# A change to a kernel

A Trainium2 kernel in raw Bass. Each change is traced through the code before it is run; then its result is given, and at the end why.

## The inputs

The reference program's inputs, by name, type and shape:

~~~text
L0_attn_x: float32 [16, 256, 128]
L0_attn_gamma_in: float32 [128]
L0_attn_Wq: float32 [128, 1024]
L0_attn_Wk: float32 [128, 1024]
L0_attn_Wv: float32 [128, 1024]
L0_attn_gnn_w: float32 [2, 64, 64]
L0_attn_gnn_b: float32 [2, 64]
L0_attn_lin_w: float32 [64, 64]
L0_attn_lin_b: float32 [64]
L0_attn_Wo: float32 [1024, 128]
L0_attn_gamma_out: float32 [128]
L0_ffn_norm_weight: float32 [128]
L0_ffn_router_weight: float32 [8, 128]
L0_ffn_gate_up_weight: float32 [8, 704, 128]
L0_ffn_down_weight: float32 [8, 128, 352]
L0_ffn_residual_alpha: float32 []
~~~

## The kernel

This version passes the check below. Parts that the changes do not touch are left out, as marked.

~~~python
# ... lines 1 to 3 stand in the diff
P = 128
BATCHES, TOKENS, DIM = 16, 256, 128
HEADS, DHEAD = 16, 64
PAIRS = HEADS // 2
DOUBLES = PAIRS // 2
TILES = TOKENS // P
HD = HEADS * DHEAD
ALL = BATCHES * TOKENS
EXPERTS, HID = 8, 352
CHOICES = 2
SIDE = TILES * CHOICES
EARLY = BATCHES - 2
ROOM = BATCHES * TILES
FIRST = EARLY * SIDE - EXPERTS
STEPS = BATCHES * SIDE + EXPERTS - 1
DONE = EARLY * SIDE + EXPERTS - 1
BINS = 2 * EXPERTS
RING = 8
CHUNK = 4
CHUNKS_OUT = BATCHES * TILES // CHUNK
CHUNKS_DONE = EARLY * TILES // CHUNK
ROWS = ALL * CHOICES
# ... lines 26 to 31 stand in the diff
EPS_LN, EPS_RMS = 1e-5, 1e-6
MASKED = -3.0e38
SCALE = DHEAD ** -0.5
f32, f32r, bf16, u32 = mybir.dt.float32, mybir.dt.float32r, mybir.dt.bfloat16, mybir.dt.uint32
ALU = mybir.AluOpType
ACT = mybir.ActivationFunctionType
X = mybir.AxisListType.X
assert SLOT_ROWS % (CLEAR * P) == 0 and RING % 2 == 0
class Signal:
    def __init__(self, sem, per):
        self.sem, self.per = sem, per
    def wait(self, engine, turn, k):
        engine.wait_ge(self.sem, turn * self.per + k)
def build_program(nc, x, wq, wk, wv, wvT, gnn_w, gnn_b, lin_wT, lin_b, wo, gamma_in, gamma_out,
                  norm_w, routerT, guT, downT, alpha, slots, pairs, out):
    ctx = ExitStack()
    attn = ExitStack()
    def sb(name, shape, dt=f32, where=ctx):
        return where.enter_context(nc.sbuf_tensor(name, shape, dt))
    def sem(name):
        return ctx.enter_context(nc.semaphore(name))
    with ctx:
        bank = [ctx.enter_context(nc.psum_tensor(f"bank{i}", [P, 512], f32)) for i in range(8)]
        x_all = sb("x_all", [P, BATCHES * TILES, DIM])
# ... lines 56 to 61 stand in the diff
        warm = sb("warm", [P, 1])
        rtT = sb("rtT", [P, EXPERTS])
        alph = sb("alph", [P, 1])
        lb = sb("lb", [P, 1])
        gin = sb("gin", [P, 1])
        yb = sb("yb", [P, 1])
        yT = sb("yT", [P, TOKENS])
# ... lines 69 to 74 left out
        z4 = sb("z4", [P, SIDE, ROW])
# ... lines 76 to 81 left out
        gap = sb("gap", [P, TILES])
        ratio = sb("ratio", [P, TILES])
# ... lines 84 to 86 left out
        eq_bf = sb("eq_bf", [P, SIDE + 1, EXPERTS], bf16)
# ... lines 88 to 91 left out
        place = sb("place", [P, SIDE, EXPERTS])
        pre_sb = sb("pre_sb", [P, SIDE + 1, EXPERTS])
        row_f = sb("row_f", [P, SIDE])
        row_now = sb("row_now", [P, SIDE], u32)
# ... lines 96 to 110 left out
        bin_tiles = sb("bin_tiles", [P, BINS])
        bin_start = sb("bin_start", [P, BINS + 1])
        bin_end = sb("bin_end", [P, BINS])
        bin_gap = sb("bin_gap", [P, BINS])
        bin_next = sb("bin_next", [P, BINS])
        step_f = sb("step_f", [P, 2, STEPS])
        step_expert = sb("step_expert", [P, STEPS], u32)
# ... lines 118 to 123 stand in the diff
        raw = at("raw", [P, 3, HD])
        wvt = at("wvt", [P, PAIRS, P])
        linT = at("linT", [P, P])
        maskf = at("maskf", [P, 2, 2, DHEAD], bf16)
        before_f = at("before_f", [P, P])
        w_hi = at("w_hi", [P, 2, HD], f32r)
        w_lo = at("w_lo", [P, 2, HD], f32r)
# ... lines 131 to 137 left out
        gt0 = at("gt0", [P, PAIRS, 2, TOKENS])
        gt1 = at("gt1", [P, PAIRS, 2, P])
        gvT = at("gvT", [P, 4, TOKENS])
        vT = at("vT", [P, PAIRS, TOKENS])
        aT = at("aT", [P, PAIRS, TOKENS])
# ... lines 143 to 148 left out
        wo_sb = at("wo_sb", [P, PAIRS, P])
# ... lines 150 to 153 left out
        lwo = at("lwo", [P, PAIRS, P])
# ... lines 155 to 170 left out
        raw_gu = sb("raw_gu", [P, 2, 2 * HID])
        dn = sb("dn", [P, EXPERTS, NC, DIM])
        gu_hi = sb("gu_hi", [P, EXPERTS, 2 * HID], f32r)
        ssg = sb("ssg", [P, 2, HID])
# ... lines 175 to 185 left out
        w_gu = [sem(f"w_gu{i}") for i in range(2)]
# ... lines 187 to 198 left out
        s_qk, a_qk = Signal(sem("s_qk"), PAIRS), Signal(sem("a_qk"), PAIRS)
        s_s = Signal(sem("s_s"), PAIRS)
        d_max = Signal(sem("d_max"), 2 * PAIRS)
        a_exp = Signal(sem("a_exp"), 2 * PAIRS)
        d_e = Signal(sem("d_e"), PAIRS)
        d_w = Signal(sem("d_w"), PAIRS)
        p_deg = Signal(sem("p_deg"), PAIRS)
        p_g = Signal(sem("p_g"), PAIRS)
        s_t, a_gt = Signal(sem("s_t"), PAIRS), Signal(sem("a_gt"), PAIRS)
        s_vt, a_vt = Signal(sem("s_vt"), 4), Signal(sem("a_vt"), 4)
        a_d = Signal(sem("a_d"), PAIRS)
        d_d = Signal(sem("d_d"), PAIRS)
        s_deg = Signal(sem("s_deg"), PAIRS)
        d_a = Signal(sem("d_a"), PAIRS)
# ... lines 213 to 216 left out
        a_f2, s_og = Signal(sem("a_f2"), DOUBLES), Signal(sem("s_og"), PAIRS)
# ... lines 218 to 222 left out
        s_lg, a_ratio = Signal(sem("s_lg"), 1), Signal(sem("a_ratio"), 1)
        d_ch = Signal(sem("d_ch"), 11)
        s_pre = Signal(sem("s_pre"), 1)
        d_pl = Signal(sem("d_pl"), 5)
        z_free = Signal(sem("z_free"), 16 * SIDE)
        w_clear, d_tab, d_pre, d_zt = sem("w_clear"), sem("d_tab"), sem("d_pre"), sem("d_zt")
        w_zin = [sem(f"w_zin{i}") for i in range(RING)]
        w_row = [sem(f"w_row{i}") for i in range(RING)]
        w_got = [sem(f"w_got{i}") for i in range(CHUNKS_OUT)]
        d_sum, p_sum, d_part, p_part = sem("d_sum"), sem("p_sum"), sem("d_part"), sem("p_part")
        s_tz, a_zh, d_zlo = Signal(sem("s_tz"), 1), Signal(sem("a_zh"), 1), Signal(sem("d_zlo"), 1)
# ... lines 234 to 240 stand in the diff
            return bass.ds(b * TILES, TILES)
        SMALL_ALL = 12 * 16
        FOLD_ALL = 6 * 16
        POWERS = (3, 9, 13)
        NORMED = 14
        GAP, ONE_HOT = 3, 7
        TABLE_FIRST, TABLE_REST = 16, 38
        LOGITS, PLACES = slice(0, TILES * EXPERTS), slice(0, (SIDE + 1) * EXPERTS)
        AUX_Z, AUX_LOGITS, AUX_PLACES = slice(P, 3 * P), slice(3 * P, 3 * P + TILES * EXPERTS), \
            slice(3 * P + TILES * EXPERTS, 3 * P + TILES * EXPERTS + (SIDE + 1) * EXPERTS)
# ... lines 251 to 265 left out
        def _(sp):
            xv = x.rearrange("(t p) d -> p t d", p=P)
            sp.dma_start(x_all[:, 0:TILES, :], xv[:, 0:TILES, :]).then_inc(w_x0, 16)
            sp.dma_start(raw[:, 0, :], wq).then_inc(w_raw[0], 16)
            sp.dma_start(raw[:, 1, :], wk).then_inc(w_raw[1], 16)
            sp.dma_start(gin[:, :], gamma_in).then_inc(w_gin, 16)
            sp.dma_start(raw[:, 2, :], wv).then_inc(w_raw[2], 16)
            sp.dma_start(wo_sb[:, :, :], wo.rearrange("(g p) d -> p g d", p=P)).then_inc(w_fold, 16)
            sp.dma_start(wvt[:, :, :], wvT.rearrange("(g p) d -> p g d", p=P)).then_inc(w_fold, 16)
            sp.wait_ge(k_pads, 1)
            for h in range(2):
                at_ = slice(h * DHEAD, (h + 1) * DHEAD)
                sp.dma_start(linT[at_, at_], lin_wT).then_inc(w_fold, 16)
                sp.dma_start(lb[at_, :], lin_b).then_inc(w_fold, 16)
            for h in range(2):
                at_ = slice(h * DHEAD, (h + 1) * DHEAD)
                for l in range(2):
                    sp.dma_start(gw[at_, l, at_], gnn_w[l]).then_inc(w_small, 16)
                    sp.dma_start(gb[at_, l:l + 1], gnn_b[l:l + 1, :].rearrange("o d -> d o")).then_inc(w_small, 16)
            for dst, src in ((normw[:, :], norm_w), (rtT[:, :], routerT),
                             (gout[:, :], gamma_out.to_broadcast([P, DIM])),
                             (alph[:, :], alpha.to_broadcast([P, 1]))):
                sp.dma_start(dst, src).then_inc(w_small, 16)
            sp.dma_start(x_all[:, TILES:, :], xv[:, TILES:, :]).then_inc(w_x, 16)
            sp.wait_ge(k_consts, 1)
            for r in range(0, SLOT_ROWS, CLEAR * P):
                sp.dma_start(slots[r:r + CLEAR * P, :].rearrange("(p r) d -> p (r d)", p=P),
                             zero[:, :]).then_inc(w_clear, 16)
            sp.wait_ge(k_low, 2)
            sp.wait_ge(k_vlow, 2)
            sp.wait_ge(k_casts, 2)
# ... lines 297 to 305 stand in the diff
            def fetch(k):
                t = slice(k * CHUNK, (k + 1) * CHUNK)
                sp.dma_start(got[:, t, :, :], pv[:, t, :, :]).then_inc(w_got[k], 16)
            def store(k):
                if k in BY_POOL:
                    sp.wait_ge(p_sum, BY_POOL.index(k) + 1)
                else:
                    sp.wait_ge(d_sum, sum(i not in BY_POOL for i in range(k)) + 1)
                t = slice(k * CHUNK, (k + 1) * CHUNK)
                sp.dma_start(ov[:, t, :], x_all[:, t, :]).then_inc(w_out, 16)
            def all_rows(j):
                for slot in range(RING):
                    sp.wait_ge(w_row[slot], 16 * used_before(j, slot))
            def load(j, row):
                if j >= RING:
                    sp.wait_ge(w_row[j % RING], 16 * (j // RING))
                sp.dma_start(zin[:, j % RING, :], slots[bass.ds(row, P), :]).then_inc(w_zin[j % RING], 16)
# ... lines 323 to 328 stand in the diff
                    z_free.wait(sp, BATCHES, 0)
                if j % RING == 0:
                    n = min(RING, STEPS - j)
                    sp.load(load_reg[:n], step_row[0:1, j:j + n])
                    rows = [sp.snap(r, min_val=0, max_val=SLOT_ROWS - P) for r in load_reg[:n]]
                load(j, rows[j % RING])
# ... lines 335 to 338 left out
                store(k)
            all_rows(STEPS)
            for k in range(CHUNKS_DONE, CHUNKS_OUT):
                fetch(k)
            for k in range(2, CHUNKS_OUT):
                store(k)
# ... lines 345 to 350 stand in the diff
            nc.gpsimd.memset(ident[:, :], 0.0)
            nc.gpsimd.memset(maskf[:, :, :, :], 0.0)
            nc.gpsimd.memset(pick[:, :, :], 0.0)
            nc.gpsimd.memset(idw[:, :], 0.0).then_inc(k_shape, 1)
            pool.wait_ge(k_shape, 1)
            nc.gpsimd.affine_select(out=ident[:, :], in_=ident[:, :], compare_op=ALU.not_equal, fill=1.0,
# ... lines 357 to 363 left out
            def low_values():
                pool.wait_ge(k_high, 3)
                for h in range(2):
                    cols = slice(h * 512, (h + 1) * 512)
                    nc.gpsimd.tensor_tensor(v_lo[:, cols], raw[:, 2, cols], v_hi[:, cols].bitcast(f32),
                                            ALU.subtract).then_inc(k_vlow, 1)
            def late_constants():
# ... lines 371 to 387 left out
                nc.gpsimd.iota(zero[:, :].rearrange("p (r d) -> p r d", d=ROW)[:, :, ID].bitcast(u32),
                               pattern=[[1, CLEAR]], base=ROWS, channel_multiplier=CLEAR)
# ... lines 390 to 396 left out
            def deviation(b, step, d_step):
                d_ln.wait(pool, b, d_step)
                nc.gpsimd.tensor_tensor(rstd[:, :], ve[:, :], half[:, 0:TILES], ALU.pow).then_inc(p_ln.sem, 1)
# ... lines 400 to 414 left out
            def token_power(p, i):
                d_st.wait(pool, p, POWERS[i])
                nc.gpsimd.tensor_tensor(rs4[:, :], ve4[:, :], half[:, :], ALU.pow).then_inc(p_st.sem, 1)
            def scatter(p, c):
                nc.gpsimd.indirect_dma_start(slots, bass.IndirectOffsetOnAxis(ap=row_now[:, c:c + 1], axis=0),
                                             z4[:, c, :], None).then_inc(z_free.sem, 16)
            def rows_out(j):
                d_zout.wait(pool, j, 1)
                nc.gpsimd.indirect_dma_start(
                    pairs, bass.IndirectOffsetOnAxis(ap=zin[:, j % RING, ID:ID + 1].bitcast(u32), axis=0),
                    zout[:, j % RING, :], None, bounds_check=ROWS - 1, oob_is_err=False).then_inc(w_row[j % RING], 16)
            def total(k, n):
                t = slice(k * CHUNK, (k + 1) * CHUNK)
                pool.wait_ge(w_got[k], 16)
                nc.gpsimd.tensor_tensor(got[:, t, 0, :], got[:, t, 0, :], got[:, t, 1, :], ALU.add).then_inc(p_part, 1)
# ... lines 430 to 439 stand in the diff
                degrees(b, 0)
                degrees(b, 1)
                graph(b, 2)
                degrees(b, 2)
                graph(b, 3)
                graph(b, 4)
# ... lines 446 to 453 left out
                graph(b, 5)
                if routed is not None:
                    for c in range(SIDE):
                        scatter(routed, c)
                degrees(b, 5)
                graph(b, 6)
# ... lines 460 to 482 stand in the diff
            deviation(0, 1, 7)
            low_values()
            late_constants()
            batch(0, None, None, 1)
            p_deg.wait(pool, 0, PAIRS)
            p_ln.wait(pool, 1, 2)
            pool.wait_ge(k_low, 2)
            pool.wait_ge(k_vlow, 2)
            pool.wait_ge(k_casts, 2)
            pool.wait_ge(k_fold, 3)
# ... lines 493 to 519 stand in the diff
            for n, k in enumerate(BY_POOL):
                total(k, n)
        @block.tensor
        def _(pe):
            def product(o, st, mo, first, last, **more):
                nc_mm = nc.tensor.matmul
                return nc_mm(o, st, mo, start=first, stop=last, **more)
# ... lines 527 to 538 left out
            def folded_rest():
                pe.wait_ge(k_kept, 2)
                for g in range(PAIRS):
                    product(bank[7][:, 0:P], wvt[:, g, :], wo_sb[:, g, :], g == 0, g == PAIRS - 1)
                for g in range(PAIRS):
                    mm = product(bank[7][:, P:P + 1], wo_sb[:, g, :], lb[:, :], g == 0, g == PAIRS - 1)
                mm.then_inc(k_fold, 1)
            def x_transposed(b, earlier):
                d_ln.wait(pe, b, 8)
                if earlier is not None:
                    a_exp.wait(pe, earlier, 2 * PAIRS - 1)
# ... lines 550 to 552 left out
            def values(b, c, earlier):
                t, h = c % 2, c // 2
                if c == 0:
# ... lines 556 to 559 left out
                    else:
                        a_gt.wait(pe, earlier, PAIRS)
                        d_z2.wait(pe, earlier, DOUBLES)
                if c == 1 and earlier is not None:
                    a_gt.wait(pe, earlier, PAIRS)
                    a_g1.wait(pe, earlier, DOUBLES)
                if c == 2 and earlier is not None:
                    a_d.wait(pe, earlier, PAIRS)
# ... lines 568 to 572 left out
            def queries_keys(b, n, earlier=None):
# ... lines 574 to 582 left out
                product3(bank[0][:, TOKENS:], w_hi[:, 1, cols], w_lo[:, 1, cols],
                         xt_hi[:, :], xt_lo[:, :]).then_inc(s_qk.sem, 1)
            def scores(b, n, before=None, routed=None):
# ... lines 586 to 589 left out
                if n == 1 and routed is not None:
                    d_ch.wait(pe, routed, 1)
# ... lines 592 to 654 left out
            def layer1(b, d):
                if isinstance(b, int) and b == 0 and d == 0:
                    pe.wait_ge(w_small, SMALL_ALL)
                a_d.wait(pe, b, 2 * d + 2)
                if d == 0:
                    a_qk.wait(pe, b, PAIRS)
# ... lines 661 to 666 left out
            def layer2_in(b, d):
                a_f1.wait(pe, b, d + 1)
                if L2_IN_BANKS[d] in (3, 4):
                    a_gt.wait(pe, b, PAIRS)
# ... lines 671 to 675 left out
            def layer2(b, d):
                a_g1.wait(pe, b, d + 1)
                if L2_BANKS[d] in (3, 4):
                    a_gt.wait(pe, b, PAIRS)
# ... lines 680 to 693 left out
            def output_graph(b, n):
                a_f2.wait(pe, b, n // 2 + 1)
                product(bank[7][:, 0:TOKENS], lwo[:, n, :],
                        f2T[:, n // 2 % 2, n % 2 * TOKENS:(n % 2 + 1) * TOKENS], False, False).then_inc(s_og.sem, 1)
            def output_attended(b, n):
                d_a.wait(pe, b, n + 1)
                mm = product(bank[7][:, 0:TOKENS], wo_sb[:, n, :], aT[:, n, :], False, n == PAIRS - 1)
                if n == PAIRS - 1:
                    mm.then_inc(s_y.sem, 1)
            def batch(b, before, routed, after):
# ... lines 704 to 715 left out
                if before is not None:
                    output_graph(before, 4)
                values_transposed(b, 2)
                if before is not None:
                    output_attended(before, 4)
                    output_graph(before, 5)
# ... lines 722 to 727 left out
                if before is not None:
                    output_attended(before, 5)
                    output_graph(before, 6)
# ... lines 731 to 733 left out
                if before is not None:
                    output_graph(before, 7)
# ... lines 736 to 738 left out
                if before is not None:
                    output_attended(before, 6)
                degrees(b, 0)
                if before is not None:
                    output_attended(before, 7)
# ... lines 744 to 761 left out
                output_attended(b, 0)
# ... lines 763 to 766 left out
                output_attended(b, 1)
# ... lines 768 to 777 left out
                output_attended(b, 2)
# ... lines 779 to 787 left out
                output_graph(b, 0)
                output_graph(b, 1)
                output_attended(b, 3)
                layer2_in(b, 2)
                layer1(b, 3)
                output_graph(b, 2)
# ... lines 794 to 802 left out
                output_graph(b, 3)
# ... lines 804 to 812 left out
            def logits(p, o):
                if isinstance(p, int) and p == BATCHES - 1:
# ... lines 815 to 820 left out
            def places(p, o, free=None):
                d_ch.wait(pe, p, ONE_HOT)
# ... lines 823 to 826 left out
                for c in range(SIDE):
                    mm = product(o[:, c + 1:, :], ones_bf[:, :],
                                 eq_bf[:, c:c + 1, :].to_broadcast([P, SIDE - c, EXPERTS]), False, c == SIDE - 1,
# ... lines 830 to 835 left out
            def slots_transposed(j):
                pe.wait_ge(w_zin[j % RING], 16 * (j // RING + 1))
                nc.tensor.transpose(bank[4][:, 0:P], zin[:, j % RING, 0:DIM], ident[:, :]).then_inc(s_tz.sem, 1)
            def sorted_gate_up(j, e):
# ... lines 840 to 842 left out
                def half_of(w, part):
                    return w[:, bass.ds(e, 1), part * HID:(part + 1) * HID].rearrange("p o h -> p (o h)")
                for part in range(2):
                    mm = product3(bank[2 * part + j % 2][:, 0:HID], sz_hi[:, j % 2, :], sz_lo[:, j % 2, :],
                                  half_of(gu_hi, part), half_of(gu_lo, part))
# ... lines 848 to 867 left out
            def sorted_down(j, e):
                a_ht.wait(pe, j, 1)
                if j >= 1:
                    d_zout.wait(pe, j - 1, 1)
                routed(j)
                for c in range(NC):
# ... lines 874 to 889 stand in the diff
                    if live(j):
                        sorted_gate_up(j, expert[j])
                    if live(j + 1):
                        d_zlo.wait(pe, j + 1, 1)
                        if j + 1 == FIRST:
# ... lines 895 to 902 stand in the diff
                    if live(j + 1):
                        expert[j + 1] = load_expert(j + 1)
                    if live(j - 1):
                        hidden_transposed(j - 1)
            pe.wait_ge(k_ident, 1)
            x_transposed(0, None)
            pe.wait_ge(k_low, 2)
            queries_keys(0, 0)
            values(0, 0, None)
            queries_keys(0, 1)
            pe.wait_ge(k_casts, 1)
            batch(0, None, None, 1)
            batch(1, 0, None, 2)
# ... lines 916 to 929 stand in the diff
        def _(act):
            def copy(o, i, **more):
                return nc.scalar.activation(o, i, ACT.Copy, **more)
            def high_weights():
                for n, o, scale in ((0, w_hi[:, 0, :], 1.0), (1, w_hi[:, 1, :], SCALE), (2, v_hi[:, :], 1.0)):
                    act.wait_ge(w_raw[n], 16)
                    copy(o, raw[:, n, :], scale=scale).then_inc(k_high, 1)
            def folded_lin(part):
                act.wait_ge(k_fold, part + 1)
                copy(lwo[:, 4 * part:4 * part + 4, :],
                     bank[7][:, :].rearrange("p (g n) -> p g n", g=4)).then_inc(k_kept, 1)
            def x_high(b):
                s_xt.wait(act, b, 1)
                copy(xt_hi[:, :], bank[6][:, 0:TOKENS], scale=gin[:, :]).then_inc(a_xt.sem, 1)
            def values(b, c):
                s_v.wait(act, b, c + 1)
                t, h = c % 2, c // 2
                copy(vnat[:, t, h * 512:(h + 1) * 512], bank[VALUE_BANKS[c]][:, :]).then_inc(a_v.sem, 1)
            def queries_keys(b, n):
                s_qk.wait(act, b, n + 1)
                copy(qk[:, n % 2, :], bank[0][:, :]).then_inc(a_qk.sem, 1)
# ... lines 951 to 960 left out
            def values_transposed(b, i):
                s_vt.wait(act, b, i + 1)
                copy(vT[:, 2 * i:2 * i + 2, :],
                     bank[TURNED_BANKS[i]][:, :].rearrange("p (n i) -> p n i", n=2)).then_inc(a_vt.sem, 1)
            def graph(b, n):
                s_t.wait(act, b, n + 1)
                copy(gt0[:, n, :, :], bank[3][:, :].rearrange("p (a i) -> p a i", a=2))
                copy(gt1[:, n, :, :], bank[4][:, 0:2 * P].rearrange("p (a i) -> p a i", a=2)).then_inc(a_gt.sem, 1)
            def mixed_values(b, n):
# ... lines 970 to 972 left out
                copy(gvT[:, n % 4, :], bank[5][:, MIX]).then_inc(a_d.sem, 1)
            def gelu1(b, d):
                if isinstance(b, int) and b == 0 and d == 0:
# ... lines 976 to 981 left out
            def layer2_in(b, d):
                s_g1.wait(act, b, d + 1)
                if d >= 2:
                    s_h2.wait(act, b, d - 1)
                copy(g1[:, d % 2, :, :, :],
                     bank[L2_IN_BANKS[d]][:, :].rearrange("p (m t d) -> p m t d", m=2, t=TILES)).then_inc(a_g1.sem, 1)
            def gelu2(b, d):
                d_z2.wait(act, b, d + 1)
                if d >= 2:
# ... lines 991 to 996 stand in the diff
                exps(b, 0, 1)
                queries_keys(b, 2)
                values(b, 2)
                exps(b, 1, 0)
                values(b, 3)
                queries_keys(b, 3)
# ... lines 1003 to 1009 left out
                if routed is not None:
                    shares_ratio(routed)
# ... lines 1012 to 1029 left out
                queries_keys(b, 7)
                graph(b, 3)
                exps(b, 6, 0)
                exps(b, 6, 1)
                mixed_values(b, 2)
                graph(b, 4)
                exps(b, 7, 0)
# ... lines 1037 to 1046 stand in the diff
                graph(b, 7)
# ... lines 1048 to 1059 stand in the diff
                    queries_keys(after, 0)
                if before is not None:
                    tokens_transposed(before, bank[6])
                if after is not None:
                    queries_keys(after, 1)
                gelu2(b, 3)
                if after is not None:
                    values(after, 0)
            def tokens_transposed(p, o):
                s_zt.wait(act, p, 1)
                copy(zT[:, :], o[:, 0:TOKENS], scale=normw[:, :]).then_inc(a_zt.sem, 1)
            def shares_ratio(p):
                d_ch.wait(act, p, GAP)
                nc.scalar.activation(ratio[:, :], gap[:, :], ACT.Exp, scale=-1.0).then_inc(a_ratio.sem, 1)
            def slots_high(j):
# ... lines 1075 to 1077 left out
                copy(sz_hi[:, j % 2, :], bank[4][:, 0:P], scale=normw[:, :]).then_inc(a_zh.sem, 1)
            def silu(j):
                s_gu.wait(act, 2 * j, 1)
                if j >= 2:
                    d_hid.wait(act, j - 2, 1)
                nc.scalar.activation(ssg[:, j % 2, :], bank[j % 2][:, 0:HID], ACT.Silu).then_inc(a_silu.sem, 1)
            def hidden_transposed(j):
                s_ht.wait(act, j, 1)
                if j >= 2:
                    s_down.wait(act, j - 2, 1)
# ... lines 1088 to 1093 stand in the diff
                    if live(j):
                        silu(j)
                    if live(j + 2):
# ... lines 1097 to 1106 stand in the diff
            act.wait_ge(w_gin, 16)
            x_high(0)
            queries_keys(0, 0)
            values(0, 0)
            queries_keys(0, 1)
            batch(0, None, None, 1)
            batch(1, 0, None, 2)
            with act.Fori(2, BATCHES - 1) as b:
# ... lines 1115 to 1118 left out
        def _(dve):
            V = nc.vector
            def low_weights(n):
                dve.wait_ge(k_high, n + 1)
                V.scalar_tensor_tensor(w_lo[:, n, :], raw[:, n, :], (1.0, SCALE)[n], w_hi[:, n, :].bitcast(f32),
                                       ALU.mult, ALU.subtract).then_inc(k_low, 1)
# ... lines 1125 to 1138 left out
            def folded_values():
# ... lines 1140 to 1143 left out
                V.tensor_tensor(cy_lo[:, :], bank[7][:, 0:P], cy_hi[:, :].bitcast(f32),
                                ALU.subtract).then_inc(k_cy, 1)
# ... lines 1146 to 1163 left out
            def normalise(b, step, power, o, src):
                p_ln.wait(dve, b, power)
                for t in range(TILES):
                    done = V.tensor_scalar(o[:, t, :], src(t), mv_[:, t, 0:1], rstd[:, t:t + 1],
                                           ALU.subtract, ALU.mult)
                done.then_inc(d_ln.sem, 1)
            def x_tile(b):
                return lambda t: x_all[:, bass.ds(b * TILES + t, 1), :].rearrange("p o d -> p (o d)")
# ... lines 1172 to 1185 left out
            def x_low(b):
                a_xt.wait(dve, b, 1)
                V.scalar_tensor_tensor(xt_lo[:, :], bank[6][:, 0:TOKENS], gin[:, :],
                                       xt_hi[:, :].bitcast(f32), ALU.mult, ALU.subtract).then_inc(d_xt.sem, 1)
# ... lines 1190 to 1214 left out
            def difference(b, n):
                s_deg.wait(dve, b, n + 1)
                V.tensor_tensor(dT[:, :], bank[5][:, MIX], vT[:, n, :], ALU.subtract).then_inc(d_d.sem, 1)
# ... lines 1218 to 1220 left out
            def output_bias(b):
                s_y.wait(dve, b, 1)
                V.tensor_scalar(yT[:, :], bank[7][:, 0:TOKENS], yb[:, :], None, ALU.add).then_inc(d_yT.sem, 1)
# ... lines 1224 to 1231 left out
                V.tensor_tensor(z1[:, d % 2, :].rearrange("p (n i) -> p n i", n=2),
                                bank[L1_BANK][:, :].rearrange("p (n i) -> p n i", n=2), vT[:, 2 * d:2 * d + 2, :],
                                ALU.add).then_inc(d_z1.sem, 1)
            def layer2_out(b, d):
                s_h2.wait(dve, b, d + 1)
                if d >= 2:
# ... lines 1238 to 1248 stand in the diff
                if routed is not None:
                    take_logits(routed, bank[6][:, LOGITS])
                if before is None:
                    small_weights()
                    dve.wait_ge(w_x, 16)
                if after is not None:
# ... lines 1255 to 1278 left out
                if before is not None:
                    output_bias(before)
# ... lines 1281 to 1325 left out
                if before is not None:
                    norm_tokens(before, 2)
                if after is not None:
                    norm_step(after, 4)
                if before is not None:
                    norm_tokens(before, 3)
# ... lines 1332 to 1340 stand in the diff
                if after is not None:
                    norm_step(after, 5)
                if before is not None:
                    norm_tokens(before, 5)
                layer1_out(b, 2)
# ... lines 1346 to 1354 stand in the diff
                    table_first(2)
                difference(b, 7)
                attended(b, 7)
                if before is not None:
                    norm_tokens(before, 7)
                    norm_tokens(before, 8)
                    norm_tokens(before, 9)
                layer1_out(b, 3)
                if after is not None:
                    x_low(after)
                if before is not None:
# ... lines 1366 to 1381 stand in the diff
                def __init__(self, steps, turn, n):
                    self.steps, self.turn, self.n = steps, turn, n
                def done(self, ins):
                    self.n += 1
                    ins.then_inc(self.steps.sem, 1)
                def ready(self):
# ... lines 1388 to 1390 left out
            def norm_tokens(p, step):
                now = tokens(p)
                x1 = x_all[:, now, :]
                def tile(whole, t):
                    return whole[:, bass.ds(p * TILES + t, 1), :].rearrange("p o d -> p (o d)")
# ... lines 1396 to 1412 left out
                def normalised(src, s, power):
                    p_st.wait(dve, p, power)
                    for t in range(TILES):
                        last = V.tensor_scalar(t4[:, t, :], src(t), mv4[:, t, 0:1], rs4[:, t:t + 1],
                                               ALU.subtract, ALU.mult)
# ... lines 1418 to 1467 left out
            def take_logits(p, o):
                s_lg.wait(dve, p, 1)
                Steps(d_ch, p, 0).done(V.tensor_copy(lg[:, :, :], o.rearrange("p (t e) -> p t e", t=TILES)))
            def choose(p, part):
                if part == 0:
                    s = Steps(d_ch, p, 1)
# ... lines 1474 to 1478 left out
                    s.done(V.tensor_tensor(gap[:, :], top[:, :, 0], top[:, :, 1], ALU.subtract))
# ... lines 1480 to 1482 left out
                elif part == 'index':
                    s = Steps(d_ch, p, 3)
# ... lines 1485 to 1489 left out
                elif part == 'hot':
                    s = Steps(d_ch, p, 5)
# ... lines 1492 to 1497 left out
                    s.done(V.tensor_copy(eq_bf[:, 0:SIDE, :], eq[:, :, :, :].rearrange("p r t e -> p (r t) e")))
                    assert s.n == ONE_HOT
                else:
                    def w(r):
                        return z4[:, r * TILES:(r + 1) * TILES, SHARE]
                    a_ratio.wait(dve, p, 1)
                    s = Steps(d_ch, p, 7)
                    s.done(V.tensor_scalar(ratio1[:, :], ratio[:, :], 1.0, None, ALU.add))
# ... lines 1506 to 1510 left out
                    s.done(V.tensor_tensor(w(1), w(0), ratio[:, :], ALU.mult))
                    assert s.n == d_ch.per
# ... lines 1513 to 1515 left out
            def place_tokens(p, part):
                if part == 0:
                    dve.wait_ge(d_pre, p + 1)
                    s = Steps(d_pl, p, 0)
                    s.done(V.tensor_tensor(place[:, :, :], pre_sb[:, 0:SIDE, :],
                                           next_row[:, :].unsqueeze(1).to_broadcast([P, SIDE, EXPERTS]), ALU.add))
# ... lines 1522 to 1524 left out
                    s.done(V.tensor_tensor(next_row[:, :], next_row[:, :], pre_sb[:, SIDE, :], ALU.add))
# ... lines 1526 to 1532 left out
            class Table:
# ... lines 1534 to 1546 left out
                def counts(self):
                    self.ready()
                    self.then(V.tensor_tensor(used[:, :], next_row[:, :], first_row[:, :], ALU.subtract))
                    self.ready()
            REST = STEPS - FIRST
            def table_first(i):
# ... lines 1553 to 1587 left out
                if i == 4:
# ... lines 1589 to 1591 left out
                    t.then(V.tensor_tensor(used[:, :], last_step[:, :], tiles_full[:, :], ALU.subtract))
                    assert t.n == TABLE_FIRST
            def table_rest(i):
# ... lines 1595 to 1597 left out
                if i == 0:
# ... lines 1599 to 1604 left out
                    t.then(V.tensor_tensor(bin_tiles[:, early], tiles_early[:, :], done[:, :], ALU.subtract))
# ... lines 1606 to 1617 left out
                if i == 3:
                    t = Table(TABLE_FIRST + 9)
                    t.ready()
                    t.then(V.tensor_tensor(bin_tiles[:, late], tiles_all[:, :], tiles_early[:, :], ALU.subtract))
# ... lines 1622 to 1626 left out
                if i == 4:
# ... lines 1628 to 1631 left out
                    t.then(V.tensor_tensor(bin_gap[:, :], bin_start[:, 1:], bin_start[:, 0:BINS], ALU.subtract))
                    t.ready()
                    t.then(V.tensor_tensor(bin_gap[:, :], bin_gap[:, :], bin_tiles[:, :], ALU.subtract))
# ... lines 1635 to 1657 left out
            def slots_low(j):
                a_zh.wait(dve, j, 1)
                V.scalar_tensor_tensor(sz_lo[:, j % 2, :], bank[4][:, 0:P], normw[:, :],
                                       sz_hi[:, j % 2, :].bitcast(f32), ALU.mult, ALU.subtract).then_inc(d_zlo.sem, 1)
            def sorted_hidden(j):
# ... lines 1663 to 1666 left out
                V.tensor_tensor(shid[:, j % 2, 0:HID], bank[2 + j % 2][:, 0:HID], ssg[:, j % 2, :],
                                ALU.mult).then_inc(d_hid.sem, 1)
            def slots_out(j):
# ... lines 1670 to 1672 left out
                V.tensor_scalar(zout[:, j % RING, :], bank[7][:, 0:DIM], zin[:, j % RING, SHARE:SHARE + 1], None,
# ... lines 1674 to 1702 left out
                    table_rest(j - 29)
            def total(k, n):
                t = slice(k * CHUNK, (k + 1) * CHUNK)
                dve.wait_ge(w_got[k], 16)
                V.tensor_tensor(got[:, t, 0, :], got[:, t, 0, :], got[:, t, 1, :], ALU.add).then_inc(d_part, 1)
                dve.wait_ge(d_part, n + 1)
                V.tensor_tensor(x_all[:, t, :], x_all[:, t, :], got[:, t, 0, :], ALU.add).then_inc(d_sum, 1)
# ... lines 1710 to 1723 stand in the diff
                        taken_from_bank(j - 2)
                        slots_out(j - 2)
                    routed(j)
            dve.wait_ge(w_x0, 16)
            for i in range(5):
                norm_step(0, i)
# ... lines 1730 to 1739 left out
            with dve.Fori(2, BATCHES - 1) as b:
# ... lines 1741 to 1745 left out
def kernel(**inputs):
    import numpy as np
    import concourse.bacc as bacc
    from concourse.bass_utils import run_bass_kernel_spmd
    a = {n[3:]: np.asarray(v) for n, v in inputs.items()}
    given = dict(
# ... lines 1752 to 1755 left out
        routerT=a["ffn_router_weight"].T, guT=a["ffn_gate_up_weight"].transpose(0, 2, 1),
# ... lines 1757 to 1760 left out
    slots = nc.dram_tensor("slots", (SLOT_ROWS, ROW), f32, kind="Internal").ap()
    pairs = nc.dram_tensor("pairs", (ROWS + CLEAR * P, DIM), f32, kind="Internal").ap()
# ... lines 1763 to 1766 left out
~~~

## The check

Each version is built for the chip and then run in the instruction-level simulator with its race detector on. The run must end, and the outputs must be finite and agree with the reference within bounds. A version can fail by a data race, a semaphore race, a deadlock, NaN or inf, wrong values, a read of memory that it has not written, or a refusal by the build. The simulator fills memory that was never written with NaN and refuses most reads of bytes that still belong to an earlier tile. The race detector takes semaphore waits and drains, with what follows from them, as order. Queue order serves between TensorE's matmuls and transposes, except in the row-tile case below; on another engine it does not order a compute instruction's write after an earlier compute instruction's read, whatever the distance. It also counts as data races, when nothing orders them, two engines on one PSUM bank and 32-partition quadrant, reads included; two matmuls from different row tiles of one tiling mode into one bank and quadrant; and two Pool instructions in which different Q7 cores both read or both write the same 16 partitions, the cores being counted from each operand's start partition. A wait on an engine's compute instruction covers its earlier compute instructions. Most reads of SBUF or PSUM bytes last written under another tensor's name are refused, padding included.

## Change 1, to the kernel above

~~~diff
--- before.py
+++ after.py
@@ -1,3 +1,4 @@
+import math
 from contextlib import ExitStack
 import concourse.bass as bass
 from concourse import mybir
@@ -26,6 +27,7 @@
 ROW = DIM + 2
 ID, SHARE = DIM, DIM + 1
 CLEAR = 8
+PART = 2 * HID // (BATCHES - 2)
 SLOT_ROWS = (EXPERTS * ROOM + EXPERTS) * P
 CHUNKS = [(c, min(P, HID - c)) for c in range(0, HID, P)]
 NC = len(CHUNKS)
@@ -56,6 +58,7 @@
         y_now = sb("y_now", [P, TILES, DIM])
         ident = sb("ident", [P, P])
         half = sb("half", [P, TILES])
+        inv_e = sb("inv_e", [P, TILES])
         gout = sb("gout", [P, DIM])
         normw = sb("normw", [P, 1])
         hold = sb("hold", [P, 2])
@@ -118,6 +121,9 @@
         step_row = sb("step_row", [P, STEPS], u32)
         zin = sb("zin", [P, RING, ROW])
         gu_lo = sb("gu_lo", [P, EXPERTS, 2 * HID], f32r)
+        zin_flat = zin[:, :, :].rearrange("p r d -> p (r d)")
+        gu_part = zin_flat[:, 0:EXPERTS * PART].rearrange("p (e h) -> p e h", e=EXPERTS)
+        gu_top = zin_flat[:, EXPERTS * PART:2 * EXPERTS * PART].bitcast(f32r).rearrange("p (e h) -> p e h", e=EXPERTS)
         zero = gu_lo[:, :, :].rearrange("p e h -> p (e h)")[:, 0:CLEAR * ROW].bitcast(f32)
         def at(name, shape, dt=f32):
             return sb(name, shape, dt, attn)
@@ -234,7 +240,8 @@
         s_gu, a_silu, d_hid = Signal(sem("s_gu"), 1), Signal(sem("a_silu"), 1), Signal(sem("d_hid"), 1)
         s_ht, a_ht = Signal(sem("s_ht"), 1), Signal(sem("a_ht"), 1)
         s_down, d_zout = Signal(sem("s_down"), 1), Signal(sem("d_zout"), 1)
-        k_gu_hi, k_gu_lo, w_out = sem("k_gu_hi"), sem("k_gu_lo"), sem("w_out")
+        k_gu_hi, w_out = sem("k_gu_hi"), sem("w_out")
+        w_part, a_top, p_low = Signal(sem("w_part"), 16), Signal(sem("a_top"), 1), Signal(sem("p_low"), 1)
         def xt(t):
             return slice(t * P, (t + 1) * P)
         def tokens(b):
@@ -297,9 +304,17 @@
             sp.wait_ge(k_fold, 3)
             for c, (at_, n) in enumerate(CHUNKS):
                 sp.dma_start(dn[0:n, :, c, :], downT[:, at_:at_ + n, :].rearrange("e p d -> p e d")).then_inc(w_dn, 16)
-            for e in range(EXPERTS):
-                if e >= 2:
-                    sp.wait_ge(k_gu_lo, e - 1)
+            for e in range(2):
+                sp.dma_start(raw_gu[:, e, :], guT[e]).then_inc(w_gu[e], 16)
+            def part_load(b):
+                sp.dma_start(gu_part, guT[:, :, bass.ds((b - 1) * PART, PART)].rearrange("e p h -> p e h")).then_inc(
+                    w_part.sem, 16)
+            part_load(1)
+            with sp.Fori(2, BATCHES - 1) as b:
+                p_low.wait(sp, b - 1, 0)
+                part_load(b)
+            for e in range(2, EXPERTS):
+                sp.wait_ge(k_gu_hi, e - 1)
                 sp.dma_start(raw_gu[:, e % 2, :], guT[e]).then_inc(w_gu[e % 2], 16)
             ov = out.rearrange("(t p) d -> p t d", p=P)
             pv = pairs[0:ROWS, :].rearrange("(t p c) d -> p t c d", p=P, c=CHOICES)
@@ -323,6 +338,7 @@
             load_reg = [sp.alloc_register(f"load_row{i}") for i in range(RING)]
             for j in range(STEPS):
                 if j == 0:
+                    p_low.wait(sp, BATCHES - 2, 0)
                     sp.wait_ge(d_tab, TABLE_FIRST)
                 if j == FIRST:
                     sp.wait_ge(d_tab, TABLE_REST)
@@ -345,6 +361,7 @@
             sp.wait_ge(w_out, 16 * CHUNKS_OUT)
         @block.gpsimd
         def _(pool):
+            nc.gpsimd.memset(inv_e[:, :], math.exp(-1.0))
             nc.gpsimd.memset(half[:, :], -0.5).then_inc(k_half, 1)
             nc.gpsimd.memset(gw[:, :, :], 0.0)
             nc.gpsimd.memset(linT[:, :], 0.0).then_inc(k_pads, 1)
@@ -430,10 +447,15 @@
                 pool.wait_ge(p_part, n + 1)
                 nc.gpsimd.tensor_tensor(x_all[:, t, :], x_all[:, t, :], got[:, t, 0, :], ALU.add).then_inc(p_sum, 1)
                 pool.wait_ge(p_sum, n + 1)
-            def gate_up_low(e):
-                pool.wait_ge(k_gu_hi, e + 1)
-                nc.gpsimd.tensor_tensor(gu_lo[:, e, :], raw_gu[:, e % 2, :], gu_hi[:, e, :].bitcast(f32),
-                                        ALU.subtract).then_inc(k_gu_lo, 1)
+            def gate_up_low(b):
+                if isinstance(b, int):
+                    pool.wait_ge(w_clear, 16 * (SLOT_ROWS // (CLEAR * P)))
+                a_top.wait(pool, b, 0)
+                nc.gpsimd.tensor_tensor(gu_lo[:, :, bass.ds((b - 1) * PART, PART)], gu_part, gu_top.bitcast(f32),
+                                        ALU.subtract).then_inc(p_low.sem, 1)
+            def shares_ratio(p):
+                d_ch.wait(pool, p, GAP)
+                nc.gpsimd.tensor_tensor(ratio[:, :], inv_e[:, :], gap[:, :], ALU.pow).then_inc(a_ratio.sem, 1)
             def batch(b, before, routed, after):
                 graph(b, 0)
                 graph(b, 1)
@@ -460,23 +482,16 @@
                 degrees(b, 6)
                 graph(b, 7)
                 degrees(b, 7)
+                if before is not None and after is not None:
+                    gate_up_low(b)
                 if after is not None:
                     deviation(after, 1, 7)
-                if after is None:
-                    for e in range(0, 2):
-                        gate_up_low(e)
                 if before is not None:
                     token_power(before, 1)
                 if routed is not None:
                     z_free.wait(pool, routed, z_free.per)
-                if after is None:
-                    for e in range(2, 4):
-                        gate_up_low(e)
                 if before is not None:
                     token_power(before, 2)
-                if after is None:
-                    for e in range(4, EXPERTS):
-                        gate_up_low(e)
             pool.wait_ge(k_half, 1)
             deviation(0, 0, 3)
             more_constants()
@@ -493,27 +508,28 @@
             nc.gpsimd.memset(dn[CHUNKS[-1][1]:P, :, NC - 1, :], 0.0).then_inc(k_dn0, 1)
             pool.wait_ge(k_dn0, 1)
             batch(1, 0, None, 2)
-            pool.wait_ge(w_clear, 16 * (SLOT_ROWS // (CLEAR * P)))
             with pool.Fori(2, BATCHES - 1) as b:
                 batch(b, b - 1, b - 2, b + 1)
             batch(BATCHES - 1, BATCHES - 2, BATCHES - 3, None)
             p, last = BATCHES - 2, BATCHES - 1
             for j in range(STEPS + 2):
-                if j == 8:
+                if j == 3:
+                    shares_ratio(p)
+                if j == 24:
+                    shares_ratio(last)
+                if j in (8, 10, 12, 14):
                     d_pl.wait(pool, p, 5)
-                    for c in range(SIDE):
-                        scatter(p, c)
+                    scatter(p, (j - 8) // 2)
                 if j == 9:
                     token_power(last, 0)
-                if j == 14:
+                if j == 15:
                     token_power(last, 1)
                 if j == 18:
                     z_free.wait(pool, last, 0)
                     token_power(last, 2)
-                if j == 29:
+                if j in (29, 31, 33, 35):
                     d_pl.wait(pool, last, 5)
-                    for c in range(SIDE):
-                        scatter(last, c)
+                    scatter(last, (j - 29) // 2)
                 if live(j - 2):
                     rows_out(j - 2)
             d_st.wait(pool, last, 11)
@@ -874,16 +890,27 @@
                     mm = product(bank[7][:, 0:DIM], shT[:, j % 2, c, :],
                                  dn[:, bass.ds(e, 1), c, :].rearrange("p o d -> p (o d)"), c == 0, c == NC - 1)
                 mm.then_inc(s_down.sem, 1)
+            def output_rest():
+                output_attended(BATCHES - 1, 4)
+                output_attended(BATCHES - 1, 5)
+                output_attended(BATCHES - 1, 6)
+                output_graph(BATCHES - 1, 4)
+                output_graph(BATCHES - 1, 5)
+                output_graph(BATCHES - 1, 6)
+                output_graph(BATCHES - 1, 7)
+                output_attended(BATCHES - 1, PAIRS - 1)
             def sorted_stage():
                 last = BATCHES - 1
                 expert = {0: load_expert(0)}
                 slots_transposed(0)
+                output_rest()
                 d_zlo.wait(pe, 0, 1)
                 slots_transposed(1)
                 d_z1.wait(pe, last, DOUBLES)
                 a_g1.wait(pe, last, DOUBLES)
                 d_z2.wait(pe, last, DOUBLES)
-                pe.wait_ge(k_gu_lo, EXPERTS)
+                p_low.wait(pe, BATCHES - 2, 0)
+                pe.wait_ge(k_gu_hi, EXPERTS)
                 pe.wait_ge(w_dn, 16 * NC)
                 pe.wait_ge(k_dn0, 1)
                 for j in range(STEPS + 2):
@@ -895,8 +922,9 @@
                             pe.wait_ge(d_tab, TABLE_REST)
                     if live(j + 2):
                         slots_transposed(j + 2)
-                    if j == 0:
+                    if j == 1:
                         output_natural(last)
+                    if j == 2:
                         d_y.wait(pe, last, 1)
                     if live(j - 2):
                         sorted_down(j - 2, expert[j - 2])
@@ -916,14 +944,6 @@
             with pe.Fori(2, BATCHES - 1) as b:
                 batch(b, b - 1, b - 2, b + 1)
             batch(BATCHES - 1, BATCHES - 2, BATCHES - 3, None)
-            output_attended(BATCHES - 1, 4)
-            output_attended(BATCHES - 1, 5)
-            output_attended(BATCHES - 1, 6)
-            output_graph(BATCHES - 1, 4)
-            output_graph(BATCHES - 1, 5)
-            output_graph(BATCHES - 1, 6)
-            output_graph(BATCHES - 1, 7)
-            output_attended(BATCHES - 1, PAIRS - 1)
             pe.wait_ge(d_tab, TABLE_FIRST)
             sorted_stage()
         @block.scalar
@@ -991,6 +1011,14 @@
                     s_og.wait(act, b, 2 * d - 2)
                 nc.scalar.activation(f2T[:, d % 2, :], z2[:, d % 2, :], ACT.Gelu,
                                      bias=gb[:, 1:2]).then_inc(a_f2.sem, 1)
+            def gate_up_top(b):
+                w_part.wait(act, b, 0)
+                copy(gu_top, gu_part).then_inc(a_top.sem, 1)
+            def gate_up_high(e):
+                act.wait_ge(w_gu[e % 2], 16 * (e // 2 + 1))
+                if e == 0:
+                    s_qk.wait(act, BATCHES - 1, PAIRS)
+                copy(gu_hi[:, e, :], raw_gu[:, e % 2, :]).then_inc(k_gu_hi, 1)
             def batch(b, before, routed, after):
                 exps(b, 0, 0)
                 values(b, 1)
@@ -1037,10 +1065,18 @@
                 exps(b, 7, 1)
                 mixed_values(b, 3)
                 gelu1(b, 0)
+                if after is None:
+                    gate_up_high(0)
+                    gate_up_high(1)
+                if before is not None and after is not None:
+                    gate_up_top(b)
                 graph(b, 5)
                 mixed_values(b, 4)
                 layer2_in(b, 0)
                 gelu1(b, 1)
+                if after is None:
+                    gate_up_high(2)
+                    gate_up_high(3)
                 mixed_values(b, 5)
                 graph(b, 6)
                 layer2_in(b, 1)
@@ -1048,12 +1084,18 @@
                 mixed_values(b, 6)
                 gelu2(b, 0)
                 gelu1(b, 2)
+                if after is None:
+                    gate_up_high(4)
+                    gate_up_high(5)
                 gelu2(b, 1)
                 mixed_values(b, 7)
                 if after is not None:
                     x_high(after)
                 layer2_in(b, 2)
                 gelu1(b, 3)
+                if after is None:
+                    gate_up_high(6)
+                    gate_up_high(7)
                 layer2_in(b, 3)
                 gelu2(b, 2)
                 if after is not None:
@@ -1088,6 +1130,7 @@
                 copy(shT[:, j % 2, :, :],
                      bank[5 + j % 2][:, 0:NC * P].rearrange("p (c n) -> p c n", c=NC)).then_inc(a_ht.sem, 1)
             def sorted_stage():
+                nc.scalar.activation(warm[:, :], half[:, 0:1], ACT.Silu)
                 slots_high(0)
                 slots_high(1)
                 for j in range(STEPS + 1):
@@ -1097,10 +1140,6 @@
                         slots_high(j + 2)
                     if live(j - 1):
                         hidden_transposed(j - 1)
-                    if j == 3:
-                        shares_ratio(BATCHES - 2)
-                    if j == 24:
-                        shares_ratio(BATCHES - 1)
             act.wait_ge(k_half, 1)
             copy(warm[:, :], half[:, 0:1])
             high_weights()
@@ -1238,11 +1277,6 @@
                     a_f2.wait(dve, b, d - 1)
                 V.tensor_tensor(z2[:, d % 2, :], bank[L2_BANKS[d]][:, :], f1T[:, d % 2, :],
                                 ALU.add).then_inc(d_z2.sem, 1)
-            def gate_up_high(e):
-                dve.wait_ge(w_gu[e % 2], 16 * (e // 2 + 1))
-                if e == 0:
-                    s_qk.wait(dve, BATCHES - 1, PAIRS)
-                V.tensor_copy(gu_hi[:, e, :], raw_gu[:, e % 2, :]).then_inc(k_gu_hi, 1)
             def batch(b, before, routed, after):
                 maxima(b, 0, 0)
                 maxima(b, 0, 1)
@@ -1332,9 +1366,6 @@
                     norm_tokens(before, 4)
                 layer2_out(b, 0)
                 if after is None:
-                    gate_up_high(0)
-                    gate_up_high(1)
-                if after is None:
                     table_first(0)
                 difference(b, 6)
                 attended(b, 6)
@@ -1346,9 +1377,6 @@
                 if before is not None:
                     norm_tokens(before, 6)
                 layer2_out(b, 1)
-                if after is None:
-                    gate_up_high(2)
-                    gate_up_high(3)
                 if after is None:
                     table_first(1)
                 if after is None:
@@ -1366,16 +1394,10 @@
                     norm_tokens(before, 10)
                 layer2_out(b, 2)
                 if after is None:
-                    gate_up_high(4)
-                    gate_up_high(5)
-                if after is None:
                     table_first(3)
                 if before is not None:
                     norm_tokens(before, 11)
                 layer2_out(b, 3)
-                if after is None:
-                    gate_up_high(6)
-                    gate_up_high(7)
                 if after is None:
                     table_first(4)
             class Steps:
@@ -1710,14 +1732,14 @@
             def sorted_stage():
                 V.memset(shid[:, :, HID:], 0.0)
                 slots_low(0)
+                output_bias(BATCHES - 1)
                 slots_low(1)
-                output_bias(BATCHES - 1)
                 for j in range(STEPS + 2):
                     if live(j):
                         sorted_hidden(j)
                     if live(j + 2):
                         slots_low(j + 2)
-                    if j == 0:
+                    if j == 1:
                         output_kept(BATCHES - 1)
                     if live(j - 2):
                         s_down.wait(dve, j - 2, 1)
~~~

### Trace

1. The diff, hunk by hunk.
 - `import math`. `PART = 2 * HID // (BATCHES - 2)`.
 - New SBUF tensor `inv_e`. New views `gu_part` and `gu_top` over `zin`.
 - Semaphore `k_gu_lo` goes; `w_part`, `a_top`, `p_low` come.
 - SP: `raw_gu` loads 0 and 1 at once, one `part_load` per batch, later `raw_gu` loads on `k_gu_hi`, and a `p_low` wait before the `zin` loads.
 - Pool: `inv_e` memset, `gate_up_low(b)` by column part, `shares_ratio` for the last two batches, a moved `w_clear` wait, and scatters spread over steps.
 - PE: `output_rest` moves behind `slots_transposed(0)`; new waits on `p_low` and `k_gu_hi`; `output_natural` moves to j == 1 and the `d_y` wait to j == 2.
 - ACT: `gate_up_top`, `gate_up_high`, a Silu on `warm`; the tail `shares_ratio` calls go.
 - DVE: `gate_up_high` goes; `output_bias` and `output_kept` move.

2. Size of the views. `zin` holds RING * ROW = 8 * 130 = 1040 floats per partition. PART = 704 // 14 = 50, because 14 * 50 = 700, with remainder 4. `gu_part` is floats 0 to 399 and `gu_top` is 400 to 799. Both fit and are disjoint. All accesses go under the name `zin`, and offsets are multiples of 4 bytes.

3. Handshake of the parts.
 - SP runs `part_load(1)` unguarded, then b = 2 waits `p_low` >= 1, b = 8 waits 7, and b = 14 waits 13.
 - ACT waits `w_part` >= 16b and writes `gu_top`, raising `a_top` to b.
 - Pool waits `a_top` >= b, reads both views and raises `p_low` to b.
 - Could ACT overwrite `gu_top` before Pool's previous read? Its wait on load b implies `p_low` >= b - 1, so no.
 - Loads of `part_load` are in flight one at a time, so the shared `w_part` cannot be filled by a later DMA.
 - The first slot load waits `p_low` >= 14 through `p_low.wait(sp, BATCHES - 2, 0)`, which closes reuse of `zin`.

4. Which columns does that cover? `pool.Fori(2, BATCHES - 1)` stands between `batch(1, ...)` and `batch(BATCHES - 1, ...)`, so its end is exclusive and b runs from 2 to 14. `gate_up_low` is called under `before is not None and after is not None`, hence for b = 1 to 14.
 - b = 1 writes `gu_lo[:, :, 0:50]`.
 - b = 8 writes 350:400.
 - b = 14 writes 650:700.
 - No call writes 700:704. Batch 0 has no `before` and batch 15 has no `after`.

5. Is there another writer of those four columns? The old Pool writer wrote `gu_lo[:, e, :]` whole and is removed. The alias `zero` covers flat floats 0 to 1039 of `gu_lo`, since CLEAR * ROW = 1040. Expert 0's columns are flat 700 to 703, inside `zero`. Its id words there are at 130k + 128, such as 648 and 778, so those four are not id words. Expert 1's columns are flat 704 + 700 = 1404 to 1407, beyond 1039. The same holds for experts 2 to 7. The diff adds no remainder write, and no printed line gives those bytes a value.

6. Are they read? `half_of(gu_lo, part)` for part 1 takes `w[:, e, 352:704]`, and `product3` is given that as its low operand with moving width HID = 352. Output columns 348 to 351 of `bank[2 + j % 2]` thus depend on columns 700:704. The waits before it, `p_low` >= 14 and `k_gu_hi` >= 8, are both met, so the matmul runs with the gap unfilled. For any step whose expert is not 0 the operand is the NaN that the simulator put into unwritten SBUF. `sorted_hidden` multiplies that bank by `ssg` into `shid[:, j % 2, 0:HID]`, and the down product spreads it over all of DIM.

7. Old contents of `gu_lo`. Clearing DMAs read `zero` while Pool may write the first part. `gate_up_low` with integer b = 1 waits for all of `w_clear` first, so the moved wait closes that.

8. `gu_hi` now comes from ACT. `raw_gu` and `dn` take 5632 + 12288 = 17920 bytes. `raw`, `wvt`, `linT`, `maskf` and `before_f` take 12288 + 4096 + 3 * 512 = 17920. If both runs start at one address, `gu_hi` lies on `w_hi` and `w_lo` and beyond. The wait `s_qk.wait(act, BATCHES - 1, PAIRS)` follows the last PE read of the weights. Tensors in left-out lines cannot be placed. Reuse of `raw_gu` is guarded by `sp.wait_ge(k_gu_hi, e - 1)`: e = 2 waits 1, e = 7 waits 6.

9. `shares_ratio` on Pool. SBUF fp32 operands are legal there, and `inv_e` is written before the `half` memset whose `k_half` Pool waits for. exp(-1) to the power gap equals exp(-gap). ACT raises `a_ratio` through turn 13 and Pool does 14 and 15. Pool's turn waits on `d_ch` of that turn, which DVE reaches after it has waited on the earlier ratio. The two incrementers are ordered.

10. Moved PE work. Can `slots_transposed(0)` hit `bank[4]` before layer 2 was read? `pe.wait_ge(d_tab, TABLE_FIRST)` precedes it, and `table_first(4)` follows `layer2_out(b, 3)` on DVE, so the reads are over. `output_bias` waits `s_y`, which `output_rest` raises; `slots_low(0)` before it needs only `slots_transposed(0)` and ACT. No cycle there. The bank of `output_natural` is left out, so whether the later `d_y` wait suffices against `hidden_transposed(0)` is open.

11. Weighing. The certain fault is arithmetic: 14 parts of 50 columns leave 4 of 704 in `gu_lo` unwritten for experts 1 to 7, on every schedule. The simulator's treatment of unwritten SBUF is a NaN fill, not a refusal like the one for another tensor's bytes, so the fault is expected to surface as NaN in the up product and the outputs. Naming it as an unwritten read is the close alternative. The possible `output_natural` conflict rests on lines not printed and ranks below.

Verdict before the run: it produces NaN or inf (chance of passing: 4 in 100).

### Result

The version read memory that it had not written, or went out of bounds.

~~~text
RuntimeError: Attempt to read data for sbuf tensor gu_lo (id: 72) accessed memory that's partially uninitialized
~~~

## Trying a fix

Step 4 found it: the message's partially uninitialized `gu_lo` is the tensor whose columns 700 to 703 no part writes, since `PART` is 50. A repair must cover 704 columns in 14 parts; widening each part to 54 at steps of 50 does so without another handshake.

~~~diff
--- before.py
+++ after.py
@@ -29,4 +29,5 @@
 CLEAR = 8
 PART = 2 * HID // (BATCHES - 2)
+WIDE = 2 * HID - (BATCHES - 3) * PART
 SLOT_ROWS = (EXPERTS * ROOM + EXPERTS) * P
 CHUNKS = [(c, min(P, HID - c)) for c in range(0, HID, P)]
@@ -123,6 +124,6 @@
         gu_lo = sb("gu_lo", [P, EXPERTS, 2 * HID], f32r)
         zin_flat = zin[:, :, :].rearrange("p r d -> p (r d)")
-        gu_part = zin_flat[:, 0:EXPERTS * PART].rearrange("p (e h) -> p e h", e=EXPERTS)
-        gu_top = zin_flat[:, EXPERTS * PART:2 * EXPERTS * PART].bitcast(f32r).rearrange("p (e h) -> p e h", e=EXPERTS)
+        gu_part = zin_flat[:, 0:EXPERTS * WIDE].rearrange("p (e h) -> p e h", e=EXPERTS)
+        gu_top = zin_flat[:, EXPERTS * WIDE:2 * EXPERTS * WIDE].bitcast(f32r).rearrange("p (e h) -> p e h", e=EXPERTS)
         zero = gu_lo[:, :, :].rearrange("p e h -> p (e h)")[:, 0:CLEAR * ROW].bitcast(f32)
         def at(name, shape, dt=f32):
@@ -308,5 +309,5 @@
                 sp.dma_start(raw_gu[:, e, :], guT[e]).then_inc(w_gu[e], 16)
             def part_load(b):
-                sp.dma_start(gu_part, guT[:, :, bass.ds((b - 1) * PART, PART)].rearrange("e p h -> p e h")).then_inc(
+                sp.dma_start(gu_part, guT[:, :, bass.ds((b - 1) * PART, WIDE)].rearrange("e p h -> p e h")).then_inc(
                     w_part.sem, 16)
             part_load(1)
@@ -452,5 +453,5 @@
                     pool.wait_ge(w_clear, 16 * (SLOT_ROWS // (CLEAR * P)))
                 a_top.wait(pool, b, 0)
-                nc.gpsimd.tensor_tensor(gu_lo[:, :, bass.ds((b - 1) * PART, PART)], gu_part, gu_top.bitcast(f32),
+                nc.gpsimd.tensor_tensor(gu_lo[:, :, bass.ds((b - 1) * PART, WIDE)], gu_part, gu_top.bitcast(f32),
                                         ALU.subtract).then_inc(p_low.sem, 1)
             def shares_ratio(p):
~~~

The last part now covers columns 650 to 703, exactly to the end. Both views take 864 of the 1040 floats of `zin`. Neighbouring parts write four columns twice with equal values, ordered through `p_low`, `w_part` and `a_top`. The remaining risk is a fault that the first one hid, such as the bank of `output_natural` against `hidden_transposed(0)`, which rests on left-out lines. A pass is more likely than not. Chance of passing: 83 in 100.

The patched version passed the check.

The pass confirms that the unwritten columns 700 to 703 were the refused fault, and that overlapping parts are accepted; the patched version was not run on a chip. The patch cures the fault and keeps the whole change. It costs only four extra columns per expert, loaded and computed in each of the first thirteen parts; in the last part the four are the missing ones. The forecast's fault behind the first one, which it rested on left-out lines, did not show in the check.

## Why change 1 failed

The rule comes from the check's text: a version can fail by a read of memory that it has not written. A tensor filled in parts must therefore be covered over the whole width that its matmuls take. Before the change each call wrote `gu_lo[:, e, :]` whole, and PE waited for `k_gu_lo` to reach `EXPERTS`, so no column could be missed.

A chip would be harmed too: the low term would take leftover SBUF bytes for four hidden columns of seven experts. The message and the repair that passed, not the printed lines alone, settle that those columns were left without a value; the size of the error on a chip was not measured.

The trace in hindsight. The cause was right, but the predicted symptom was not: NaN in the outputs was forecast, and the run stopped at a refused read. Steps 4 to 6 decided the cause, and their column counts recount correctly.

Step 6 is false in "so the matmul runs with the gap unfilled": the message shows the read of `gu_lo` refused, so the NaN that the step carries on to the down product never got there. Step 11 is false in "a NaN fill, not a refusal": the partly unwritten read was refused.

Steps 8 and 10 rested partly on left-out lines: tensor placement, and the bank of `output_natural`. The patched version keeps those parts, and its pass settles both for the check, not for a chip.

To carry over. When one whole-tensor write is split into equal parts by a floor division, multiply parts by width and compare with the width the readers take; if columns are left over and a matmul reads them, expect this simulator to refuse that read of never-written SBUF rather than let NaN through.
